# A change to a kernel

A Trainium2 kernel in raw Bass. Each change is traced through the code before it is run; then its result is given, and at the end why.

## The inputs

From the reference program:

~~~python
kernel_name = 'mk_cond_seq_d1_seqx_r4_b30a02'
~~~

The reference program's inputs, by name, type and shape:

~~~text
x: float32 [2, 1024, 256]
cond_1024: float32 [2, 256]
L0_cond_norm1_w: float32 [256]
L0_cond_film1_w: float32 [256, 512]
L0_cond_film1_b: float32 [512]
L0_cond_q_w: float32 [256, 256]
L0_cond_q_b: float32 [256]
L0_cond_k_w: float32 [256, 256]
L0_cond_k_b: float32 [256]
L0_cond_v_w: float32 [256, 256]
L0_cond_v_b: float32 [256]
L0_cond_proj_w: float32 [256, 256]
L0_cond_proj_b: float32 [256]
L0_cond_norm2_w: float32 [256]
L0_cond_film2_w: float32 [256, 512]
L0_cond_film2_b: float32 [512]
L0_cond_mlp_w1: float32 [256, 1024]
L0_cond_mlp_b1: float32 [1024]
L0_cond_mlp_w2: float32 [1024, 256]
L0_cond_mlp_b2: float32 [256]
~~~

## The kernel

This version passes the check below. Parts that the changes do not touch are left out, as marked.

~~~python
from contextlib import ExitStack
import concourse.bass as bass
from concourse import mybir
F32 = mybir.dt.float32
F32R = mybir.dt.float32r
ALU = mybir.AluOpType
ACT = mybir.ActivationFunctionType
AX_X = mybir.AxisListType.X
ds = bass.ds
P = 128
HI, LO = 0, 1
PASSES = [(LO, HI), (HI, LO), (HI, HI)]
EPS = 1e-6
NORM, FB, VB, B1 = (0, 8), (2, 10), 6, 14
NVEC = 22
def film_block_kernel(nc, x, vectors, rows, qk_weights, vp_weights, k_w, film1_wT, film2_wT, out_bias,
                      mlp_w1, mlp_w2, out):
    B, N, D = x.shape
    H = mlp_w1.shape[2]
    DT = D // P
    HT = H // P
    KT = N // P
    TILES = B * KT
    GT = 4
    GW = GT * P
    GROUPS = TILES // GT
    SCALE = float(D) ** -0.5
    LAG = 4
    EARLY = 4
    Q = 32
    QT = P // Q
    VW = D + 2
    assert (B, D, GROUPS, TILES % 2, GW) == (2, 256, 4, 0, 512)
    KW = D + 2
    ctx = ExitStack()
    with ctx:
        def sb(name, shape, dt=F32):
            return ctx.enter_context(nc.sbuf_tensor(name, shape, dt))
        def sem(name):
            return ctx.enter_context(nc.semaphore(name))
        psum = ctx.enter_context(nc.psum_tensor("psum", [P, 8, 512], F32))
        x_rows = sb("x_rows", [P, TILES, D])
        hT = sb("hT", [P, 2, DT, B * N], F32R)
        G_all = sb("G_all", [P, TILES, 2, DT, P], F32R)
        V_all = sb("V_all", [P, TILES, 2, D], F32R)
# ... lines 46 to 51 left out
        keys_first = sb("keys_first", [P, 2, QT, KT, Q])
        crossing = nc.dram_tensor("crossing", [TILES, P, N], F32)
        rows_crossing = nc.dram_tensor("rows_crossing", [GROUPS, P, GT * D], F32)
        xn = sb("xn", [P, GT, D])
        h_full = sb("h_full", [P, DT, GW])
        ident = sb("ident", [P, P])
        vcol = sb("vcol", [P, NVEC])
        add_row = sb("add_row", [P, 2, D])
        coef = sb("coef", [P, 2, B, 2 * DT])
        film_sum = sb("film_sum", [P, 2, B, 2 * DT])
        small = sb("small", [P, 8])
        sumsq = sb("sumsq", [P, 2 * TILES])
        meansq = sb("meansq", [P, 2 * TILES])
# ... lines 65 to 71 left out
        at = [0]
        def weight(width):
            part = raw[:, at[0]:at[0] + DT * width]
            at[0] += DT * width
            return part.rearrange("p (t n) -> p t n", t=DT)
        qk_raw, wvT, wp = weight(D + KW), weight(D), weight(D)
        wqT, wkT = qk_raw[:, :, 0:D], qk_raw[:, :, D:]
        QK_END, VP_END = DT * (D + KW), at[0]
        film_wT = [weight(2 * D).rearrange("p t n -> p (t n)").rearrange("p (k d) -> p k d", d=D) for _ in range(2)]
        cond_rows = [keys_first[:, 0, :, :, :].rearrange("p a k n -> p (a k n)")[:, 0:B * D].rearrange(
            "p (r n) -> p r n", n=D), xn[:, 0:B, :]]
        turned = [turned_even[:, :], raw[:, VP_END:VP_END + N]]
        w1_raw, w2_raw = raw[:, 0:DT * H], raw[:, 0:HT * D]
        turned_rows = raw[:, 0:GT * D]
        columns_first = raw[:, GT * D:2 * GT * D].rearrange("p (a d j n) -> p a d j n", a=QT, d=DT, j=GT)
        flat_probs = probs[:, :, :].rearrange("p a n -> p (a n)")
        bv_wide = flat_probs[:, 0:DT * P].rearrange("p (t n) -> p t n", t=DT)
        wk = flat_probs[:, 256:256 + DT * D].rearrange("p (t n) -> p t n", t=DT)
        bias_rows = flat_probs[:, 768:768 + 2 * D].rearrange("p (r n) -> p r n", n=D)
        gelu_full = flat_probs[:, 0:1024].rearrange("p (a n) -> p a n", a=2)
        gelu = G_all[:, :, :, :, :].rearrange("p t a d n -> p (t a d n)").rearrange(
            "p (m a n) -> p m a n", m=HT, a=2)
# ... lines 94 to 98 left out
        w2_parts = w2[:, :, :, :].rearrange("p t a n -> p a t n")
        def bank(i, w=512):
            return psum[:, i, 0:w]
        vec_in, wvp_in, rows_in, w1_in = map(sem, ("vec_in", "wvp_in", "rows_in", "w1_in"))
        w2_in = [sem(f"w2_in{n}") for n in range(4)]
        wqk_in = [sem(f"wqk_in{e}") for e in range(DT)]
        film_in = [sem("film1_in"), sem("film2_in")]
# ... lines 106 to 110 left out
        half_added = sem("half_added")
        rows_turned, rows_out, columns_in = sem("rows_turned"), sem("rows_out"), sem("columns_in")
        zeroed, ident_ready, ones_ready = sem("zeroed"), sem("ident_ready"), sem("ones_ready")
        k_in, wide_in, film_sums = sem("k_in"), sem("wide_in"), sem("film_sums")
        shift_ready, coef_ready = sem("shift_ready"), sem("coef_ready")
        qk_done, qk_hi, qk_ready = sem("qk_done"), sem("qk_hi"), sem("qk_ready")
        vp_done, vp_hi, vp_ready = sem("vp_done"), sem("vp_hi"), sem("vp_ready")
        bias_ready = sem("bias_ready")
        wide_ready, addrow_done, addrow_ready = sem("wide_ready"), sem("addrow_done"), sem("addrow_ready")
# ... lines 120 to 122 left out
        xT_done, h_done, h_hi, h_ready = sem("xT_done"), sem("h_done"), sem("h_hi"), sem("h_ready")
        G_done, G_hi, G_ready = sem("G_done"), sem("G_hi"), sem("G_ready")
        V_done, V_hi, V_ready = sem("V_done"), sem("V_hi"), sem("V_ready")
# ... lines 126 to 130 left out
        key_terms, bias2_added, bias_scaled = map(sem, ("key_terms", "bias2_added", "bias_scaled"))
# ... lines 132 to 137 left out
        def _(sp):
            def load(dst, src, done):
                sp.dma_start(dst, src).then_inc(done, 16)
            def load_x(g):
                b, t = divmod(g * GT, KT)
                load(x_rows[:, g * GT:(g + 1) * GT, :], x_v[:, b, t:t + GT, :], x_in[g])
            load(x_rows[:, 0:GT // 2, :], x_v[:, 0, 0:GT // 2, :], x_half_in)
            load(x_rows[:, GT // 2:GT, :], x_v[:, 0, GT // 2:GT, :], x_in[0])
            for e in range(DT):
                load(qk_raw[:, e, :], qk_weights[:, e, :], wqk_in[e])
            load(vcol[:, :], vectors, vec_in)
            load(cond_rows[0], rows[0:B, :].partition_broadcast(P), wide_in)
            load(film_wT[0], film1_wT, film_in[0])
            load(raw[:, QK_END:VP_END], vp_weights, wvp_in)
            load_x(1)
            load(wk, k_w, k_in)
            load(bias_rows[:, :, :], rows[B:B + 2, :].partition_broadcast(P), k_in)
            load(add_row[:, :, :], out_bias.partition_broadcast(P), rows_in)
            load_x(2)
            load_x(3)
            load(film_wT[1], film2_wT, film_in[1])
            sp.wait_ge(addrow_done, 1)
            load(w1_raw.rearrange("p (t n) -> p t n", t=DT), mlp_w1, w1_in)
            sp.wait_ge(coef_ready, B)
            sp.wait_ge(xT_done, GROUPS)
            load(cond_rows[1], rows[0:B, :].partition_broadcast(P), wide_in)
            for t in range(TILES):
                if 5 <= t < 9:
                    sp.wait_ge(mlp_ready, t - 4)
                    load(w2_raw[:, (t - 5) * 512:(t - 4) * 512].rearrange("p (t n) -> p t n", n=D),
                         mlp_w2[:, (t - 5) * 2:(t - 4) * 2, :], w2_in[t - 5])
                sp.wait_ge(turned_out[t % 2], 16 * (t // 2 + 1))
                if t >= 2:
                    sp.wait_ge(probsT_ready, t - 1)
                for q in range(QT):
                    sp.dma_start(
# ... lines 174 to 176 left out
            def cross_rows(g):
                sp.wait_ge(rows_turned, g)
                sp.dma_start(rows_crossing[g, :, :], turned_rows).then_inc(rows_out, 16)
                sp.wait_ge(rows_out, 16 * g)
                sp.wait_ge(h_done, DT * (GROUPS + g))
                for q in range(QT):
                    sp.dma_start(
                        columns_first[q * Q:(q + 1) * Q, :, :, :, :].rearrange("p a d j n -> p a (d j n)"),
                        rows_crossing[g, :, q * GT * DT * Q:(q + 1) * GT * DT * Q].rearrange("(a p) n -> p a n", p=Q),
                    ).then_inc(columns_in, 16)
            def store_rows(g):
                b, first = divmod(g * GT, KT)
                for j, end in ((0, 2), (2, 3), (3, 4)) if g == GROUPS - 1 else ((0, 2), (2, 4)):
                    sp.wait_ge(rows_done, TILES + g * GT + end)
                    sp.dma_start(out_v[:, b, first + j:first + end, :],
                                 x_rows[:, g * GT + j:g * GT + end, :]).then_inc(stored, 16)
# ... lines 193 to 196 left out
            for g in range(1, GROUPS):
                store_rows(g)
            sp.wait_ge(stored, 16 * (TILES // 2 + 1))
        @block.gpsimd
        def _(pool):
            pool.memset(ident[:, :], 0.0).then_inc(zeroed, 1)
            pool.memset(power[:, :], -0.5).then_inc(ones_ready, 1)
            pool.wait_ge(zeroed, 1)
            pool.affine_select(out=ident[:, :], in_=ident[:, :], compare_op=ALU.not_equal, fill=1.0,
                               base=0, pattern=[[-1, P]], channel_multiplier=1).then_inc(ident_ready, 1)
            pool.wait_ge(ones_ready, 1)
            def inverse_rms(n):
                cols = ds(n * GT, GT)
                pool.wait_ge(sq_done, n + 1)
                if n < GROUPS:
                    pool.wait_ge(dve_sq_done, n + 1)
                pool.tensor_scalar(meansq[:, cols], sumsq[:, cols], 1.0 / D, EPS, ALU.mult, ALU.add
                                   ).then_inc(mean_done, 1)
                pool.wait_ge(mean_done, n + 1)
                pool.tensor_tensor(rstd[:, cols], meansq[:, cols], power[:, :], ALU.pow).then_inc(rstd_done, 1)
            def high_columns(n, g):
                for d in range(DT):
                    pool.wait_ge(h_done, n * DT + d + 1)
                    pool.tensor_scalar(hT[:, HI, d, g * GW:(g + 1) * GW], h_full[:, d, :], 1.0, 0.0, ALU.mult, ALU.add
                                       ).then_inc(h_hi, 1)
            def normed_rows(n, tiles):
                pool.wait_ge(rstd_done, n + 1)
                for j in tiles:
                    t = n * GT + j
                    pool.tensor_scalar(xn[:, j, :], x_rows[:, t, :], rstd[:, t:t + 1], 0.0, ALU.mult, ALU.add
                                       ).then_inc(xn_done, 1)
            inverse_rms(0)
            normed_rows(0, range(GT // 2, GT))
            pool.wait_ge(vec_in, 16)
            pool.wait_ge(ident_ready, 1)
            for d in range(DT):
                pool.tensor_scalar(bv_wide[:, d, :], ident[:, :], 0.0, vcol[:, VB + d:VB + d + 1], ALU.mult, ALU.add
                                   ).then_inc(wide_ready, 1)
            for g in range(1, GROUPS):
                if g > 2:
                    inverse_rms(g)
                high_columns(g - 1, g - 1)
                if g <= 2:
                    inverse_rms(g)
                pool.wait_ge(xT_done, g)
                normed_rows(g, range(GT if g > 1 else GT - 1))
            high_columns(GROUPS - 1, GROUPS - 1)
            def split_weights(src, dst, chunk, first):
                pool.tensor_scalar(dst[:, HI], src, 1.0, 0.0, ALU.mult, ALU.add).then_inc(mlp_hi, 1)
                pool.wait_ge(mlp_hi, first + chunk + 1)
                pool.tensor_tensor(dst[:, LO], src, dst[:, HI].bitcast(F32), ALU.subtract).then_inc(mlp_ready, 1)
            def split_w1(chunk):
                s = slice(chunk * 512, chunk * 512 + 512)
                split_weights(w1_raw[:, s], w1_flat[:, :, s], chunk, 0)
            def split_w2(chunk):
                tiles = slice(2 * chunk, 2 * chunk + 2)
                split_weights(w2_raw.rearrange("p (t n) -> p t n", n=D)[:, tiles, :], w2_parts[:, :, tiles, :], chunk, 4)
            def second_bias(t):
                row = x_rows[:, ds(t, 1), :].rearrange("p t n -> p (t n)")
                pool.tensor_tensor(row, row, add_row[:, 1, :], ALU.add).then_inc(bias2_added, 1)
            pool.wait_ge(addrow_ready, 1)
            pool.wait_ge(xn_done, TILES)
# ... lines 259 to 286 left out
        def _(act):
            def squares(g, tiles=GT):
                act.wait_ge(x_in[g] if g > 0 else x_half_in, 16)
                for j in range(tiles):
                    t = g * GT + j
                    last = act.activation(V_all[:, t, 0, :], x_rows[:, t, :], ACT.Square,
                                          accum_out=sumsq[:, t:t + 1])
                last.then_inc(sq_done, 1)
            def columns(n, which, b, first=0):
                act.wait_ge(xT_done, n + 1)
                for d in range(DT):
                    act.activation(h_full[:, d, :], bank(first + d), ACT.Identity, bias=coef[:, which, b, DT + d],
                                   scale=coef[:, which, b, d]).then_inc(h_done, 1)
            def high_G(g):
                for d in range(DT):
                    act.wait_ge(G_done, DT * g + d + 1)
                    act.activation(G_all[:, g * GT:(g + 1) * GT, HI, d, :],
                                   bank(2 + d).rearrange("p (t n) -> p t n", t=GT), ACT.Identity,
                                   bias=small[:, d:d + 1]).then_inc(G_hi, 1)
            def high_V(g, tiles=range(GT)):
                for j in tiles:
                    act.wait_ge(V_done, GT * g + j + 1)
                    act.copy(V_all[:, g * GT + j, HI, :], bank(4 + j, D)).then_inc(V_hi, 1)
            squares(0, GT // 2)
            for i in range(DT):
                act.wait_ge(qk_done, i + 1)
                act.activation(qk_w[:, HI, i, :], bank(4 + i, D), ACT.Copy, scale=SCALE).then_inc(qk_hi, 1)
                act.activation(vp_w[:, HI, i, D:VW], bank(4 + i)[:, D:VW], ACT.Copy, scale=SCALE).then_inc(qk_hi, 1)
            act.wait_ge(coef_ready, 1)
            columns(0, 0, slice(0, 1))
            squares(1, GT // 2)
            act.wait_ge(vp_done, 1)
            act.copy(vp_w[:, HI, :, 0:D], bank(6).rearrange("p (t n) -> p t n", t=DT)).then_inc(vp_hi, 1)
            squares(2, GT // 2)
            act.wait_ge(bias_scaled, 1)
            high_G(0)
            for g in range(1, GROUPS):
                act.wait_ge(h_ready, DT * g)
                act.wait_ge(coef_ready, g // 2 + 1)
                columns(g, 0, slice(g // 2, g // 2 + 1))
                high_V(g - 1)
# ... lines 328 to 330 left out
            def exp(t):
                parity = t % 2
                act.wait_ge(exp_bias_ready, t + 1)
                if t >= 2:
                    act.wait_ge(blocks_turned, t - 1)
                act.activation(probs[:, parity, :], psum[:, 2 * parity:2 * parity + 2, :].rearrange("p a n -> p (a n)"),
                               ACT.Exp, bias=exp_bias[:, t:t + 1], scale=1.0,
                               accum_out=row_sum[:, t:t + 1]).then_inc(exp_done, 1)
            def crossed_hi(t):
                act.wait_ge(keys_in[t % 2], 16 * QT * (t // 2 + 1))
                if t == 0:
                    act.wait_ge(V_done, TILES)
                if t >= 2:
                    act.wait_ge(attn_done, t - 1)
                act.copy(probsT[:, t % 2, HI, :, :].rearrange("p k (a n) -> p k a n", n=Q),
                         keys_first[:, t % 2, :, :, :].rearrange("p a k n -> p k a n")).then_inc(probsT_hi, 1)
            def store_turned(t):
                act.wait_ge(blocks_turned, t + 1)
                act.dma_start(crossing[t, :, :], turned[t % 2]).then_inc(turned_out[t % 2], 16)
            def squares_after(g, tiles=range(GT), place=lambda j: xn[:, j, :]):
                act.wait_ge(rows_done, g * GT + GT)
                if g <= 1:
# ... lines 353 to 407 left out
            def mlp(g):
                for m in range(0 if g else EARLY, HT):
                    gelu_tile(g, m, g > 0)
                    if m == 5 and g + 1 < GROUPS:
                        columns_after(g + 1)
                    if m == 6 and g + 2 < GROUPS:
                        squares_after(g + 2)
            for g in range(GROUPS):
                mlp(g)
        @block.vector
        def _(dve):
            def film_products(f, b, place, parts=range(2 * DT)):
                for k in parts:
                    dve.tensor_tensor_reduce(place(b * 2 * DT + k), film_wT[f][:, k, :], cond_rows[f][:, b, :], 1.0, 0.0,
                                             ALU.mult, ALU.add, film_sum[:, f, b, k:k + 1]).then_inc(film_sums, 1)
            def coefficients(f, b):
                n = f * B + b + 1
                dve.wait_ge(film_sums, 2 * DT * n)
                if n == 1:
                    dve.wait_ge(vec_in, 16)
                dve.tensor_tensor(coef[:, f, b, :], film_sum[:, f, b, :], vcol[:, FB[f]:FB[f] + 2 * DT], ALU.add
                                  ).then_inc(shift_ready, 1)
                dve.wait_ge(shift_ready, n)
                dve.scalar_tensor_tensor(out=coef[:, f, b, 0:DT], in0=coef[:, f, b, 0:DT], scalar=1.0,
                                         in1=vcol[:, NORM[f]:NORM[f] + DT], op0=ALU.add, op1=ALU.mult
                                         ).then_inc(coef_ready, 1)
            def normed_rows(n, t, tiles=range(GT)):
                dve.wait_ge(rstd_done, n + 1)
                for j in tiles:
                    dve.tensor_scalar(xn[:, j, :], x_rows[:, ds(t + j, 1), :].rearrange("p t n -> p (t n)"),
                                      rstd[:, ds(n * GT + j, 1)], None, ALU.mult).then_inc(xn_done, 1)
            def turn_rows(g):
                dve.wait_ge(xn_done, TILES + GT * (g + 1))
                dve.wait_ge(mlp_ready, 8)
                if g > 1:
                    dve.wait_ge(rows_out, 16 * (g - 1))
                dve.transpose(turned_rows.rearrange("p (q d j n) -> p d j q n", q=QT, d=DT, j=GT),
                              xn[:, :, :].rearrange("p j (d q n) -> p d j q n", d=DT, q=QT)).then_inc(rows_turned, 1)
            def squares(g):
                dve.wait_ge(x_in[g], 16)
                for t in range(g * GT + GT // 2, (g + 1) * GT):
                    last = dve.tensor_tensor_reduce(V_all[:, t, 0, :], x_rows[:, t, :], x_rows[:, t, :], 1.0, 0.0,
                                                    ALU.mult, ALU.add, sumsq[:, t:t + 1])
                last.then_inc(dve_sq_done, 1)
            def low_columns(n, tokens, parts=range(DT)):
                for d in parts:
                    dve.wait_ge(h_hi, n * DT + (d + 1))
                    dve.tensor_tensor(hT[:, LO, d, tokens], h_full[:, d, :], hT[:, HI, d, tokens].bitcast(F32),
                                      ALU.subtract).then_inc(h_ready, 1)
            def g_place(part):
                return lambda n: G_all[:, n, part, :, :].rearrange("p t n -> p (t n)")
            squares(0)
            normed_rows(0, 0, range(GT // 2))
            dve.wait_ge(wide_in, 16)
            dve.wait_ge(film_in[0], 16)
            film_products(0, 0, g_place(LO))
            coefficients(0, 0)
            for i in range(DT):
                dve.wait_ge(qk_hi, 2 * i + 2)
                for w, cols in ((qk_w[:, :, i, :], slice(0, D)), (vp_w[:, :, i, D:VW], slice(D, VW))):
                    dve.scalar_tensor_tensor(out=w[:, LO, :], in0=bank(4 + i)[:, cols], scalar=SCALE,
                                             in1=w[:, HI, :].bitcast(F32), op0=ALU.mult, op1=ALU.subtract
                                             ).then_inc(qk_ready, 1)
            squares(1)
            low_columns(0, slice(0, GW))
            dve.wait_ge(k_in, 32)
            bq, bk = bias_rows[:, 0, :], bias_rows[:, 1, :]
            for n, (a, b) in enumerate([(wk[:, j, :], bq) for j in range(DT)] + [(bk, bq)]):
                dve.tensor_tensor_reduce(g_place(HI)(n), a, b, 1.0, 0.0,
                                         ALU.mult, ALU.add, small[:, n:n + 1]).then_inc(bias_ready, 1)
            dve.wait_ge(vp_hi, 1)
            dve.tensor_tensor(vp_w[:, LO, :, 0:D], bank(6).rearrange("p (t n) -> p t n", t=DT),
                              vp_w[:, HI, :, 0:D].bitcast(F32), ALU.subtract).then_inc(vp_ready, 1)
            dve.wait_ge(xT_done, 1)
            normed_rows(1, GT, range(GT - 1, GT))
            dve.wait_ge(addrow_done, 1)
            dve.wait_ge(rows_in, 16)
            dve.tensor_tensor(add_row[:, 0, :], bank(7, D), add_row[:, 0, :], ALU.add).then_inc(addrow_ready, 1)
            dve.wait_ge(bias_ready, DT + 1)
            dve.tensor_scalar(small[:, 0:DT + 1], small[:, 0:DT + 1], SCALE, None, ALU.mult).then_inc(bias_scaled, 1)
            dve.wait_ge(bias_scaled, 1)
            def low_G(g):
                for d in range(DT):
                    dve.wait_ge(G_hi, DT * g + d + 1)
                    dve.scalar_tensor_tensor(out=G_all[:, g * GT:(g + 1) * GT, LO, d, :],
                                             in0=bank(2 + d).rearrange("p (t n) -> p t n", t=GT),
                                             scalar=small[:, d:d + 1],
                                             in1=G_all[:, g * GT:(g + 1) * GT, HI, d, :].bitcast(F32),
                                             op0=ALU.add, op1=ALU.subtract).then_inc(G_ready, 1)
            def low_V(g, tiles=range(GT)):
                for j in tiles:
                    t = g * GT + j
                    dve.wait_ge(V_hi, t + 1)
                    dve.tensor_tensor(V_all[:, t, LO, :], bank(4 + j, D), V_all[:, t, HI, :].bitcast(F32),
                                      ALU.subtract).then_inc(V_ready, 1)
            def group_terms(g):
                dve.tensor_scalar(key_term[:, g * GT:(g + 1) * GT], psum[:, 4:8, D:D + 1].rearrange("p a n -> p (a n)"),
                                  small[:, 2:3], None, ALU.add).then_inc(key_terms, 1)
            def late_place(n):
                return V_all[:, TILES - GT + n % GT, LO, :]
            film_products(0, 1, late_place)
            coefficients(0, 1)
            squares(2)
            low_G(0)
            for g in range(1, GROUPS):
                low_columns(g, slice(g * GW, (g + 1) * GW))
                low_V(g - 1)
                group_terms(g - 1)
                if g == 1:
                    squares(3)
                low_G(g)
            def row_maximum(t):
                col, parity = slice(t, t + 1), t % 2
                dve.wait_ge(scores_done, t + 1)
                dve.reduce_max(row_max[:, col], psum[:, 2 * parity:2 * parity + 2, :].rearrange("p a n -> p (a n)"),
                               AX_X, negate=True).then_inc(max_done, 1)
                dve.wait_ge(max_done, t + 1)
                dve.tensor_scalar(exp_bias[:, col], row_max[:, col], key_term[:, col], key_term[:, col],
                                  ALU.subtract, ALU.add).then_inc(exp_bias_ready, 1)
            def turn_blocks(t):
                dve.wait_ge(exp_done, t + 1)
                if t >= 2:
                    dve.wait_ge(turned_out[t % 2], 16 * (t // 2))
                dve.transpose(turned[t % 2].rearrange("p (q k n) -> p k q n", q=QT, k=KT),
                              probs[:, t % 2, :].rearrange("p (k q n) -> p k q n", k=KT, q=QT)
                              ).then_inc(blocks_turned, 1)
            def crossed_lo(t):
                dve.wait_ge(probsT_hi, t + 1)
                hi, lo = (probsT[:, t % 2, part, :, :].rearrange("p k (a n) -> p k a n", n=Q) for part in (HI, LO))
                dve.tensor_tensor(lo, keys_first[:, t % 2, :, :, :].rearrange("p a k n -> p k a n"),
                                  hi.bitcast(F32), ALU.subtract).then_inc(probsT_ready, 1)
            def add_attention(t):
                col = slice(t, t + 1)
                dve.wait_ge(attn_done, t + 1)
                dve.reciprocal(row_inv[:, col], row_sum[:, col]).then_inc(inv_done, 1)
                dve.wait_ge(inv_done, t + 1)
                dve.wait_ge(residual_ready, t + 1)
                dve.scalar_tensor_tensor(out=x_rows[:, t, :], in0=bank(6 + t % 2, D), scalar=row_inv[:, col],
                                         in1=x_rows[:, t, :], op0=ALU.mult, op1=ALU.add).then_inc(rows_done, 1)
            for t in range(TILES):
                if 2 <= t < LAG:
# ... lines 549 to 561 left out
                    turn_blocks(t)
                if t >= LAG:
                    add_attention(t - LAG)
                if LAG <= t < LAG + 2 * DT * B:
                    b, k = divmod(t - LAG, 2 * DT)
                    if t == LAG:
                        dve.wait_ge(film_in[1], 16)
                        dve.wait_ge(wide_in, 32)
                    film_products(1, b, lambda n: h_full[:, 0, 0:D], (k,))
                    if k == 2 * DT - 1:
                        coefficients(1, b)
                if t in (TILES - 5, TILES - 4):
                    normed_rows(GROUPS, 0, range(2) if t == TILES - 5 else range(2, GT))
                if t == TILES - 1:
# ... lines 576 to 582 left out
            def gelu_low(g, m):
                n = g * HT + m
                dve.wait_ge(gelu_done, n * 2 + 2)
                dve.tensor_tensor(gelu[:, m, LO, :], gelu_full[:, m % 2, :], gelu[:, m, HI, :].bitcast(F32),
                                  ALU.subtract).then_inc(gelu_ready, 1)
# ... lines 588 to 596 left out
            def finished_rows(g):
                for j in range(GT):
                    dve.wait_ge(mlp_done, g * GT + (j + 1))
                    dve.wait_ge(bias2_added, g * GT + (j + 1))
                    row = x_rows[:, g * GT + j, :]
                    if g < GROUPS - 1:
                        dve.tensor_tensor(row, bank(4 + j)[:, D:2 * D], row, ALU.add).then_inc(half_added, 1)
                        dve.wait_ge(half_added, g * GT + (j + 1))
                    dve.tensor_tensor(row, bank(4 + j, D), row, ALU.add).then_inc(rows_done, 1)
            def mlp(g):
                for m in range(0 if g else EARLY, HT):
                    gelu_low(g, m)
                    if m == 0 and g + 1 < GROUPS:
                        turn_rows(g + 1)
                    if m == 0:
                        finished_rows(g - 1)
                    if m == 6 and g + 1 < GROUPS:
                        low_columns(g + (GROUPS + 1), slice(g * GW + GW, g * GW + 2 * GW))
                    if m == HT - 1 and g + 2 < GROUPS:
                        normed_rows(g + (GROUPS + 2), g * GT + 2 * GT)
# ... lines 617 to 620 left out
        def _(pe):
            def transpose_rows(n, first=0):
                pe.wait_ge(xn_done, n * GT + GT)
                for d in range(DT):
                    for j in range(GT):
                        last = pe.transpose(bank(first + d)[:, j * P:(j + 1) * P], xn[:, j, d * P:(d + 1) * P], ident[:, :])
                last.then_inc(xT_done, 1)
            def split_matmul(dst, stationary, moving, tiles):
                n = len(tiles) * len(PASSES)
                for a, b in PASSES:
                    for k in tiles:
                        n -= 1
                        last = pe.matmul(dst, stationary(a, k), moving(b, k),
                                         start=(n == len(tiles) * len(PASSES) - 1), stop=(n == 0))
                return last
            def project_g(g):
                if g > 0:
                    pe.wait_ge(G_ready, DT * g)
                s = slice(g * GW, (g + 1) * GW)
                pe.wait_ge(h_hi, DT * (g + 1))
                for j in range(DT):
                    for k in range(DT):
                        pe.matmul(bank(2 + j), qk_w[:, LO, k, j * P:(j + 1) * P], hT[:, HI, k, s],
                                  start=(k == 0), stop=False)
                pe.wait_ge(h_ready, DT * (g + 1))
                for j in range(DT):
                    for part in (LO, HI):
                        for k in range(DT):
                            last = pe.matmul(bank(2 + j), qk_w[:, HI, k, j * P:(j + 1) * P], hT[:, part, k, s],
                                             start=False, stop=(part == HI and k == DT - 1))
                    last.then_inc(G_done, 1)
            def project_v(g, tiles=range(GT)):
                for j in tiles:
                    if g > 0:
                        pe.wait_ge(V_ready, GT * (g - 1) + j + 1)
                        if j == 0:
                            pe.wait_ge(key_terms, g)
                    t = g * GT + j
                    split_matmul(bank(4 + j, VW), lambda a, k: hT[:, a, k, t * P:(t + 1) * P],
                                 lambda b, k: vp_w[:, b, k, :], range(DT)).then_inc(V_done, 1)
            for e in range(DT):
                pe.wait_ge(wqk_in[e], 16)
                for i in range(DT):
                    last = pe.matmul(bank(4 + i, KW), wqT[:, e, i * P:(i + 1) * P], wkT[:, e, :],
                                     start=(e == 0), stop=(e == DT - 1))
                    if e == DT - 1:
                        last.then_inc(qk_done, 1)
            pe.wait_ge(ident_ready, 1)
            transpose_rows(0)
            pe.wait_ge(wvp_in, 16)
            for i in range(DT):
                for e in range(DT):
                    last = pe.matmul(bank(6)[:, i * D:(i + 1) * D], wvT[:, e, i * P:(i + 1) * P], wp[:, e, :],
                                     start=(e == 0), stop=(e == DT - 1))
            last.then_inc(vp_done, 1)
            pe.wait_ge(wide_ready, DT)
            for e in range(DT):
                last = pe.matmul(bank(7, D), bv_wide[:, e, :], wp[:, e, :], start=(e == 0), stop=(e == DT - 1))
            last.then_inc(addrow_done, 1)
            def scores(t):
                if t >= 2:
                    pe.wait_ge(exp_done, t - 1)
                for half in range(2):
                    keys = slice(t // KT * N + half * 512, t // KT * N + half * 512 + 512)
                    last = split_matmul(bank(2 * (t % 2) + half), lambda a, k: G_all[:, t, a, k, :],
                                        lambda s, k: hT[:, s, k, keys], range(DT))
                last.then_inc(scores_done, 1)
            def attention(t):
                pe.wait_ge(probsT_ready, t + 1)
                if t == 0:
                    pe.wait_ge(key_terms, GROUPS)
                    pe.wait_ge(V_ready, TILES)
                if t >= 2:
                    pe.wait_ge(rows_done, t - 1)
                n = 0
                for k in range(KT):
                    for a, s in PASSES:
                        last = pe.matmul(bank(6 + t % 2, D), probsT[:, t % 2, a, k, :], V_all[:, t // KT * KT + k, s, :],
                                         start=(n == 0), stop=(n == KT * len(PASSES) - 1))
                        n += 1
                last.then_inc(attn_done, 1)
            pe.wait_ge(qk_ready, 2 * DT)
            for g in range(GROUPS):
                project_g(g)
                if g + 1 < GROUPS:
                    pe.wait_ge(h_done, DT * (g + 1))
                    transpose_rows(g + 1)
                else:
# ... lines 709 to 719 left out
            project_v(GROUPS - 1, range(2, GT))
            for t in range(3, TILES):
                scores(t)
                if t >= LAG:
                    attention(t - LAG)
                if t == TILES - 3:
                    transpose_rows(GROUPS, 4)
            def hidden(g, m, before=True):
                n = g * HT + m
                if before:
                    pe.wait_ge(gelu_done, n * 2 - 2)
                split_matmul(bank(2 + m % 2), lambda a, k: w1[:, a, k, m * P:(m + 1) * P],
                             lambda b, k: hT[:, b, k, ds(g * GW, GW)], range(DT)).then_inc(hidden_done, 1)
            def project_hidden(g, m, before=True):
                pe.wait_ge(gelu_ready, g * HT + (m + 1))
                for j in range(GT):
# ... lines 736 to 749 left out
                    if m == HT - 1:
                        last.then_inc(mlp_done, 1)
            def mlp(g, before):
                for m in range(HT):
                    if before or m >= EARLY:
                        if m == 0:
                            pe.wait_ge(h_ready, g * DT + DT * (GROUPS + 1))
                        hidden(g, m)
                    if m >= 2:
                        project_hidden(g, m - 2, before)
                    elif before:
                        project_hidden(g - 1, HT - 2 + m)
# ... lines 762 to 776 left out
def laid_out(x, cond_1024, **w):
    import numpy as np
    w = {k.removeprefix("L0_cond_"): np.asarray(v) for k, v in w.items()}
    def by_partition(a):
        return np.ascontiguousarray(a.reshape(-1, P, a.shape[1]).transpose(1, 0, 2))
    def side_by_side(*arrays):
        return np.ascontiguousarray(np.concatenate([by_partition(a).reshape(P, -1) for a in arrays], axis=1))
    wk_bk = np.concatenate([w["k_w"].T, w["k_b"].reshape(-1, 1), w["k_b"].reshape(-1, 1)], axis=1)
    vectors = [w[n] for n in ("norm1_w", "film1_b", "v_b", "norm2_w", "film2_b", "mlp_b1")]
    vectors = np.concatenate([v.reshape(-1, P) for v in vectors], axis=0)
    return {
        "x": np.ascontiguousarray(x),
        "vectors": np.ascontiguousarray(vectors.T),
        "rows": np.concatenate([np.asarray(cond_1024), w["q_b"][None], w["k_b"][None]], axis=0),
        "qk_weights": by_partition(np.concatenate([w["q_w"].T, wk_bk], axis=1)),
        "vp_weights": side_by_side(w["v_w"].T, w["proj_w"]),
        "k_w": by_partition(w["k_w"]),
        "film1_wT": by_partition(w["film1_w"].T),
        "film2_wT": by_partition(w["film2_w"].T),
        "out_bias": np.stack([w["proj_b"], w["mlp_b2"]]),
        "mlp_w1": by_partition(w["mlp_w1"]),
        "mlp_w2": by_partition(w["mlp_w2"]),
    }
def kernel(**inputs):
# ... lines 801 to 805 left out
    for name, a in laid_out(**inputs).items():
        arrays[f"in_{name}_dram"] = a
        args.append(nc.dram_tensor(f"in_{name}_dram", a.shape, _mybir.dt.from_np(a.dtype), kind="ExternalInput").ap())
    shape = arrays["in_x_dram"].shape
    args.append(nc.dram_tensor("out_0_dram", shape, _mybir.dt.float32, kind="ExternalOutput").ap())
# ... lines 811 to 814 left out
~~~

## The check

Each version is built for the chip and then run in the instruction-level simulator with its race detector on. The run must end, and the outputs must be finite and agree with the reference within bounds. A version can fail by a data race, a semaphore race, a deadlock, NaN or inf, wrong values, a read of memory that it has not written, or a refusal by the build. The simulator fills memory that was never written with NaN and refuses most reads of bytes that still belong to an earlier tile. The race detector takes semaphore waits and drains, with what follows from them, as order. Queue order serves between TensorE's matmuls and transposes, except in the row-tile case below; on another engine it does not order a compute instruction's write after an earlier compute instruction's read, whatever the distance. It also counts as data races, when nothing orders them, two engines on one PSUM bank and 32-partition quadrant, reads included; two matmuls from different row tiles of one tiling mode into one bank and quadrant; and two Pool instructions in which different Q7 cores both read or both write the same 16 partitions, the cores being counted from each operand's start partition. A wait on an engine's compute instruction covers its earlier compute instructions. Most reads of SBUF or PSUM bytes last written under another tensor's name are refused, padding included.

## Change 1, to the kernel above

~~~diff
--- before.py
+++ after.py
@@ -12,8 +12,10 @@
 PASSES = [(LO, HI), (HI, LO), (HI, HI)]
 EPS = 1e-6
 NORM, FB, VB, B1 = (0, 8), (2, 10), 6, 14
-NVEC = 22
-def film_block_kernel(nc, x, vectors, rows, qk_weights, vp_weights, k_w, film1_wT, film2_wT, out_bias,
+COND, QB, KB = 22, 26, 28
+NVEC = 30
+FILM_AT, BIAS_AT = (320, 328), 384
+def film_block_kernel(nc, x, vectors, qk_weights, vp_weights, film1_w, film2_w, out_bias,
                       mlp_w1, mlp_w2, out):
     B, N, D = x.shape
     H = mlp_w1.shape[2]
@@ -27,6 +29,7 @@
     SCALE = float(D) ** -0.5
     LAG = 4
     EARLY = 4
+    WARM = 24
     Q = 32
     QT = P // Q
     VW = D + 2
@@ -58,7 +61,7 @@
         vcol = sb("vcol", [P, NVEC])
         add_row = sb("add_row", [P, 2, D])
         coef = sb("coef", [P, 2, B, 2 * DT])
-        film_sum = sb("film_sum", [P, 2, B, 2 * DT])
+        bias_pair = sb("bias_pair", [P, DT])
         small = sb("small", [P, 8])
         sumsq = sb("sumsq", [P, 2 * TILES])
         meansq = sb("meansq", [P, 2 * TILES])
@@ -77,17 +80,14 @@
         qk_raw, wvT, wp = weight(D + KW), weight(D), weight(D)
         wqT, wkT = qk_raw[:, :, 0:D], qk_raw[:, :, D:]
         QK_END, VP_END = DT * (D + KW), at[0]
-        film_wT = [weight(2 * D).rearrange("p t n -> p (t n)").rearrange("p (k d) -> p k d", d=D) for _ in range(2)]
-        cond_rows = [keys_first[:, 0, :, :, :].rearrange("p a k n -> p (a k n)")[:, 0:B * D].rearrange(
-            "p (r n) -> p r n", n=D), xn[:, 0:B, :]]
+        film_w = [weight(2 * D) for _ in range(2)]
         turned = [turned_even[:, :], raw[:, VP_END:VP_END + N]]
         w1_raw, w2_raw = raw[:, 0:DT * H], raw[:, 0:HT * D]
         turned_rows = raw[:, 0:GT * D]
         columns_first = raw[:, GT * D:2 * GT * D].rearrange("p (a d j n) -> p a d j n", a=QT, d=DT, j=GT)
         flat_probs = probs[:, :, :].rearrange("p a n -> p (a n)")
         bv_wide = flat_probs[:, 0:DT * P].rearrange("p (t n) -> p t n", t=DT)
-        wk = flat_probs[:, 256:256 + DT * D].rearrange("p (t n) -> p t n", t=DT)
-        bias_rows = flat_probs[:, 768:768 + 2 * D].rearrange("p (r n) -> p r n", n=D)
+        ones = flat_probs[:, 256:256 + P]
         gelu_full = flat_probs[:, 0:1024].rearrange("p (a n) -> p a n", a=2)
         gelu = G_all[:, :, :, :, :].rearrange("p t a d n -> p (t a d n)").rearrange(
             "p (m a n) -> p m a n", m=HT, a=2)
@@ -111,7 +111,7 @@
         half_added = sem("half_added")
         rows_turned, rows_out, columns_in = sem("rows_turned"), sem("rows_out"), sem("columns_in")
         zeroed, ident_ready, ones_ready = sem("zeroed"), sem("ident_ready"), sem("ones_ready")
-        k_in, wide_in, film_sums = sem("k_in"), sem("wide_in"), sem("film_sums")
+        ones_set, film_done, bias_paired = sem("ones_set"), sem("film_done"), sem("bias_paired")
         shift_ready, coef_ready = sem("shift_ready"), sem("coef_ready")
         qk_done, qk_hi, qk_ready = sem("qk_done"), sem("qk_hi"), sem("qk_ready")
         vp_done, vp_hi, vp_ready = sem("vp_done"), sem("vp_hi"), sem("vp_ready")
@@ -143,24 +143,18 @@
                 load(x_rows[:, g * GT:(g + 1) * GT, :], x_v[:, b, t:t + GT, :], x_in[g])
             load(x_rows[:, 0:GT // 2, :], x_v[:, 0, 0:GT // 2, :], x_half_in)
             load(x_rows[:, GT // 2:GT, :], x_v[:, 0, GT // 2:GT, :], x_in[0])
+            load(vcol[:, :], vectors, vec_in)
+            load(film_w[0], film1_w, film_in[0])
             for e in range(DT):
                 load(qk_raw[:, e, :], qk_weights[:, e, :], wqk_in[e])
-            load(vcol[:, :], vectors, vec_in)
-            load(cond_rows[0], rows[0:B, :].partition_broadcast(P), wide_in)
-            load(film_wT[0], film1_wT, film_in[0])
+            load_x(1)
             load(raw[:, QK_END:VP_END], vp_weights, wvp_in)
-            load_x(1)
-            load(wk, k_w, k_in)
-            load(bias_rows[:, :, :], rows[B:B + 2, :].partition_broadcast(P), k_in)
+            load_x(2)
             load(add_row[:, :, :], out_bias.partition_broadcast(P), rows_in)
-            load_x(2)
             load_x(3)
-            load(film_wT[1], film2_wT, film_in[1])
+            load(film_w[1], film2_w, film_in[1])
             sp.wait_ge(addrow_done, 1)
             load(w1_raw.rearrange("p (t n) -> p t n", t=DT), mlp_w1, w1_in)
-            sp.wait_ge(coef_ready, B)
-            sp.wait_ge(xT_done, GROUPS)
-            load(cond_rows[1], rows[0:B, :].partition_broadcast(P), wide_in)
             for t in range(TILES):
                 if 5 <= t < 9:
                     sp.wait_ge(mlp_ready, t - 4)
@@ -204,6 +198,7 @@
             pool.wait_ge(zeroed, 1)
             pool.affine_select(out=ident[:, :], in_=ident[:, :], compare_op=ALU.not_equal, fill=1.0,
                                base=0, pattern=[[-1, P]], channel_multiplier=1).then_inc(ident_ready, 1)
+            pool.memset(ones, 1.0).then_inc(ones_set, 1)
             pool.wait_ge(ones_ready, 1)
             def inverse_rms(n):
                 cols = ds(n * GT, GT)
@@ -239,7 +234,7 @@
                 if g <= 2:
                     inverse_rms(g)
                 pool.wait_ge(xT_done, g)
-                normed_rows(g, range(GT if g > 1 else GT - 1))
+                normed_rows(g, range(GT if g > 2 else GT // 2))
             high_columns(GROUPS - 1, GROUPS - 1)
             def split_weights(src, dst, chunk, first):
                 pool.tensor_scalar(dst[:, HI], src, 1.0, 0.0, ALU.mult, ALU.add).then_inc(mlp_hi, 1)
@@ -308,13 +303,13 @@
                     act.wait_ge(V_done, GT * g + j + 1)
                     act.copy(V_all[:, g * GT + j, HI, :], bank(4 + j, D)).then_inc(V_hi, 1)
             squares(0, GT // 2)
+            act.wait_ge(coef_ready, 1)
+            columns(0, 0, slice(0, 1))
             for i in range(DT):
                 act.wait_ge(qk_done, i + 1)
                 act.activation(qk_w[:, HI, i, :], bank(4 + i, D), ACT.Copy, scale=SCALE).then_inc(qk_hi, 1)
                 act.activation(vp_w[:, HI, i, D:VW], bank(4 + i)[:, D:VW], ACT.Copy, scale=SCALE).then_inc(qk_hi, 1)
-            act.wait_ge(coef_ready, 1)
-            columns(0, 0, slice(0, 1))
-            squares(1, GT // 2)
+            squares(1, 1)
             act.wait_ge(vp_done, 1)
             act.copy(vp_w[:, HI, :, 0:D], bank(6).rearrange("p (t n) -> p t n", t=DT)).then_inc(vp_hi, 1)
             squares(2, GT // 2)
@@ -416,16 +411,11 @@
                 mlp(g)
         @block.vector
         def _(dve):
-            def film_products(f, b, place, parts=range(2 * DT)):
-                for k in parts:
-                    dve.tensor_tensor_reduce(place(b * 2 * DT + k), film_wT[f][:, k, :], cond_rows[f][:, b, :], 1.0, 0.0,
-                                             ALU.mult, ALU.add, film_sum[:, f, b, k:k + 1]).then_inc(film_sums, 1)
             def coefficients(f, b):
                 n = f * B + b + 1
-                dve.wait_ge(film_sums, 2 * DT * n)
-                if n == 1:
-                    dve.wait_ge(vec_in, 16)
-                dve.tensor_tensor(coef[:, f, b, :], film_sum[:, f, b, :], vcol[:, FB[f]:FB[f] + 2 * DT], ALU.add
+                dve.wait_ge(film_done, f + 1)
+                sums = psum[:, 7, FILM_AT[f]:FILM_AT[f] + 2 * DT * B].rearrange("p (m r) -> p r m", r=B)
+                dve.tensor_tensor(coef[:, f, b, :], sums[:, b, :], vcol[:, FB[f]:FB[f] + 2 * DT], ALU.add
                                   ).then_inc(shift_ready, 1)
                 dve.wait_ge(shift_ready, n)
                 dve.scalar_tensor_tensor(out=coef[:, f, b, 0:DT], in0=coef[:, f, b, 0:DT], scalar=1.0,
@@ -443,9 +433,9 @@
                     dve.wait_ge(rows_out, 16 * (g - 1))
                 dve.transpose(turned_rows.rearrange("p (q d j n) -> p d j q n", q=QT, d=DT, j=GT),
                               xn[:, :, :].rearrange("p j (d q n) -> p d j q n", d=DT, q=QT)).then_inc(rows_turned, 1)
-            def squares(g):
+            def squares(g, first=GT // 2):
                 dve.wait_ge(x_in[g], 16)
-                for t in range(g * GT + GT // 2, (g + 1) * GT):
+                for t in range(g * GT + first, (g + 1) * GT):
                     last = dve.tensor_tensor_reduce(V_all[:, t, 0, :], x_rows[:, t, :], x_rows[:, t, :], 1.0, 0.0,
                                                     ALU.mult, ALU.add, sumsq[:, t:t + 1])
                 last.then_inc(dve_sq_done, 1)
@@ -454,37 +444,32 @@
                     dve.wait_ge(h_hi, n * DT + (d + 1))
                     dve.tensor_tensor(hT[:, LO, d, tokens], h_full[:, d, :], hT[:, HI, d, tokens].bitcast(F32),
                                       ALU.subtract).then_inc(h_ready, 1)
-            def g_place(part):
-                return lambda n: G_all[:, n, part, :, :].rearrange("p t n -> p (t n)")
             squares(0)
             normed_rows(0, 0, range(GT // 2))
-            dve.wait_ge(wide_in, 16)
-            dve.wait_ge(film_in[0], 16)
-            film_products(0, 0, g_place(LO))
+            dve.wait_ge(vec_in, 16)
+            dve.tensor_tensor(bias_pair[:, :], vcol[:, QB:QB + DT], vcol[:, KB:KB + DT], ALU.mult).then_inc(bias_paired, 1)
             coefficients(0, 0)
+            coefficients(0, 1)
+            squares(1, 1)
             for i in range(DT):
                 dve.wait_ge(qk_hi, 2 * i + 2)
                 for w, cols in ((qk_w[:, :, i, :], slice(0, D)), (vp_w[:, :, i, D:VW], slice(D, VW))):
                     dve.scalar_tensor_tensor(out=w[:, LO, :], in0=bank(4 + i)[:, cols], scalar=SCALE,
                                              in1=w[:, HI, :].bitcast(F32), op0=ALU.mult, op1=ALU.subtract
                                              ).then_inc(qk_ready, 1)
-            squares(1)
             low_columns(0, slice(0, GW))
-            dve.wait_ge(k_in, 32)
-            bq, bk = bias_rows[:, 0, :], bias_rows[:, 1, :]
-            for n, (a, b) in enumerate([(wk[:, j, :], bq) for j in range(DT)] + [(bk, bq)]):
-                dve.tensor_tensor_reduce(g_place(HI)(n), a, b, 1.0, 0.0,
-                                         ALU.mult, ALU.add, small[:, n:n + 1]).then_inc(bias_ready, 1)
+            dve.wait_ge(bias_ready, 1)
+            dve.tensor_scalar(small[:, 0:DT + 1], psum[:, 7, BIAS_AT:BIAS_AT + DT + 1], SCALE, None, ALU.mult
+                              ).then_inc(bias_scaled, 1)
+            dve.wait_ge(xT_done, 1)
+            normed_rows(1, GT, range(GT // 2, GT))
             dve.wait_ge(vp_hi, 1)
             dve.tensor_tensor(vp_w[:, LO, :, 0:D], bank(6).rearrange("p (t n) -> p t n", t=DT),
                               vp_w[:, HI, :, 0:D].bitcast(F32), ALU.subtract).then_inc(vp_ready, 1)
-            dve.wait_ge(xT_done, 1)
-            normed_rows(1, GT, range(GT - 1, GT))
+            squares(2)
             dve.wait_ge(addrow_done, 1)
             dve.wait_ge(rows_in, 16)
             dve.tensor_tensor(add_row[:, 0, :], bank(7, D), add_row[:, 0, :], ALU.add).then_inc(addrow_ready, 1)
-            dve.wait_ge(bias_ready, DT + 1)
-            dve.tensor_scalar(small[:, 0:DT + 1], small[:, 0:DT + 1], SCALE, None, ALU.mult).then_inc(bias_scaled, 1)
             dve.wait_ge(bias_scaled, 1)
             def low_G(g):
                 for d in range(DT):
@@ -503,17 +488,14 @@
             def group_terms(g):
                 dve.tensor_scalar(key_term[:, g * GT:(g + 1) * GT], psum[:, 4:8, D:D + 1].rearrange("p a n -> p (a n)"),
                                   small[:, 2:3], None, ALU.add).then_inc(key_terms, 1)
-            def late_place(n):
-                return V_all[:, TILES - GT + n % GT, LO, :]
-            film_products(0, 1, late_place)
-            coefficients(0, 1)
-            squares(2)
             low_G(0)
             for g in range(1, GROUPS):
                 low_columns(g, slice(g * GW, (g + 1) * GW))
                 low_V(g - 1)
                 group_terms(g - 1)
                 if g == 1:
+                    dve.wait_ge(xT_done, 2)
+                    normed_rows(2, 2 * GT, range(GT // 2, GT))
                     squares(3)
                 low_G(g)
             def row_maximum(t):
@@ -562,14 +544,8 @@
                     turn_blocks(t)
                 if t >= LAG:
                     add_attention(t - LAG)
-                if LAG <= t < LAG + 2 * DT * B:
-                    b, k = divmod(t - LAG, 2 * DT)
-                    if t == LAG:
-                        dve.wait_ge(film_in[1], 16)
-                        dve.wait_ge(wide_in, 32)
-                    film_products(1, b, lambda n: h_full[:, 0, 0:D], (k,))
-                    if k == 2 * DT - 1:
-                        coefficients(1, b)
+                if t in (LAG, LAG + 1):
+                    coefficients(1, t - LAG)
                 if t in (TILES - 5, TILES - 4):
                     normed_rows(GROUPS, 0, range(2) if t == TILES - 5 else range(2, GT))
                 if t == TILES - 1:
@@ -658,7 +634,15 @@
                     t = g * GT + j
                     split_matmul(bank(4 + j, VW), lambda a, k: hT[:, a, k, t * P:(t + 1) * P],
                                  lambda b, k: vp_w[:, b, k, :], range(DT)).then_inc(V_done, 1)
-            for e in range(DT):
+            def film(f):
+                pe.wait_ge(film_in[f], 16)
+                for m in range(2 * DT):
+                    at = FILM_AT[f] + m * B
+                    for k in range(DT):
+                        last = pe.matmul(psum[:, 7, at:at + B], film_w[f][:, k, m * P:(m + 1) * P],
+                                         vcol[:, COND + k * B:COND + (k + 1) * B], start=(k == 0), stop=(k == DT - 1))
+                last.then_inc(film_done, 1)
+            def query_key(e):
                 pe.wait_ge(wqk_in[e], 16)
                 for i in range(DT):
                     last = pe.matmul(bank(4 + i, KW), wqT[:, e, i * P:(i + 1) * P], wkT[:, e, :],
@@ -666,17 +650,27 @@
                     if e == DT - 1:
                         last.then_inc(qk_done, 1)
             pe.wait_ge(ident_ready, 1)
+            for n in range(WARM):
+                pe.transpose(bank(n % 2)[:, 0:P], ident[:, :], ident[:, :])
+            pe.wait_ge(vec_in, 16)
+            film(0)
+            query_key(0)
             transpose_rows(0)
+            query_key(1)
             pe.wait_ge(wvp_in, 16)
             for i in range(DT):
                 for e in range(DT):
                     last = pe.matmul(bank(6)[:, i * D:(i + 1) * D], wvT[:, e, i * P:(i + 1) * P], wp[:, e, :],
                                      start=(e == 0), stop=(e == DT - 1))
             last.then_inc(vp_done, 1)
-            pe.wait_ge(wide_ready, DT)
-            for e in range(DT):
-                last = pe.matmul(bank(7, D), bv_wide[:, e, :], wp[:, e, :], start=(e == 0), stop=(e == DT - 1))
-            last.then_inc(addrow_done, 1)
+            pe.wait_ge(bias_paired, 1)
+            pe.wait_ge(ones_set, 1)
+            for j in range(DT + 1):
+                for e in range(DT):
+                    kw, qb = ((wkT[:, e, j * P:(j + 1) * P], vcol[:, QB + e:QB + e + 1]) if j < DT else
+                              (ones, bias_pair[:, e:e + 1]))
+                    last = pe.matmul(psum[:, 7, BIAS_AT + j:BIAS_AT + j + 1], kw, qb, start=(e == 0), stop=(e == DT - 1))
+            last.then_inc(bias_ready, 1)
             def scores(t):
                 if t >= 2:
                     pe.wait_ge(exp_done, t - 1)
@@ -702,6 +696,11 @@
             pe.wait_ge(qk_ready, 2 * DT)
             for g in range(GROUPS):
                 project_g(g)
+                if g == 0:
+                    pe.wait_ge(wide_ready, DT)
+                    for e in range(DT):
+                        last = pe.matmul(bank(7, D), bv_wide[:, e, :], wp[:, e, :], start=(e == 0), stop=(e == DT - 1))
+                    last.then_inc(addrow_done, 1)
                 if g + 1 < GROUPS:
                     pe.wait_ge(h_done, DT * (g + 1))
                     transpose_rows(g + 1)
@@ -720,6 +719,8 @@
             project_v(GROUPS - 1, range(2, GT))
             for t in range(3, TILES):
                 scores(t)
+                if t == LAG:
+                    film(1)
                 if t >= LAG:
                     attention(t - LAG)
                 if t == TILES - 3:
@@ -783,16 +784,15 @@
         return np.ascontiguousarray(np.concatenate([by_partition(a).reshape(P, -1) for a in arrays], axis=1))
     wk_bk = np.concatenate([w["k_w"].T, w["k_b"].reshape(-1, 1), w["k_b"].reshape(-1, 1)], axis=1)
     vectors = [w[n] for n in ("norm1_w", "film1_b", "v_b", "norm2_w", "film2_b", "mlp_b1")]
-    vectors = np.concatenate([v.reshape(-1, P) for v in vectors], axis=0)
+    cond_by_tile = np.asarray(cond_1024).reshape(2, -1, P).transpose(1, 0, 2)
+    vectors = np.concatenate([v.reshape(-1, P) for v in vectors + [cond_by_tile, w["q_b"], w["k_b"]]], axis=0)
     return {
         "x": np.ascontiguousarray(x),
         "vectors": np.ascontiguousarray(vectors.T),
-        "rows": np.concatenate([np.asarray(cond_1024), w["q_b"][None], w["k_b"][None]], axis=0),
         "qk_weights": by_partition(np.concatenate([w["q_w"].T, wk_bk], axis=1)),
         "vp_weights": side_by_side(w["v_w"].T, w["proj_w"]),
-        "k_w": by_partition(w["k_w"]),
-        "film1_wT": by_partition(w["film1_w"].T),
-        "film2_wT": by_partition(w["film2_w"].T),
+        "film1_w": by_partition(w["film1_w"]),
+        "film2_w": by_partition(w["film2_w"]),
         "out_bias": np.stack([w["proj_b"], w["mlp_b2"]]),
         "mlp_w1": by_partition(w["mlp_w1"]),
         "mlp_w2": by_partition(w["mlp_w2"]),
~~~

### Trace

1. The diff, hunk by hunk.
- Constants: `COND, QB, KB = 22, 26, 28`, `NVEC = 30`, `FILM_AT = (320, 328)`, `BIAS_AT = 384`, `WARM = 24`.
- `film_sum` becomes `bias_pair` [128, 2]; `film_w` keeps the `raw` ranges; `ones` is `flat_probs[:, 256:384]`.
- Semaphores `ones_set`, `film_done`, `bias_paired` replace `k_in`, `wide_in`, `film_sums`.
- SP: loads reordered; the `coef_ready` and `xT_done` waits go with the `cond_rows[1]` load.
- Pool: memset of `ones`; `normed_rows` of groups 1 and 2 shrinks to tiles 0 and 1.
- ACT: `columns(0)` moves before the qk copies; `squares(1, 1)`.
- DVE: `coefficients` reads bank 7, columns 320 to 335; `bias_pair`; `small` comes from bank 7, columns 384 to 386; more `normed_rows`; `squares(2)` moves before the `add_row` add.
- PE: `film`, `query_key`, warm-up transposes in banks 0 and 1, bias matmuls in bank 7; the addrow matmul moves after `project_g(0)`; `film(1)` follows `scores(4)`.
- Host: `vectors` gains cond, q_b and k_b.

2. Layout. The rows of `vectors` are 2+4+2+2+4+8 = 22, then `cond_by_tile` as (k, b) gives columns 22 to 25, q_b 26 to 27, k_b 28 to 29. `COND + k * B` selects tile k with both batches. `film` writes column `FILM_AT[f] + m*2 + b`, and `"p (m r) -> p r m"` reads it back per b. The bias matmul with `wkT[:, e, j*P:(j+1)*P]` contracts over the same index as `wqT` does in `query_key`, as the old `wk` times `bq` sum did. The values agree.

3. PSUM groups. `query_key(0)` opens banks 4 and 5; `transpose_rows(0)` between the halves touches banks 0 and 1 only, so the written-bits of 4 and 5 survive. In bank 7 each group of `film` and of the bias loop completes before the next `start`, which clears bits and leaves data. All operands are fp32 SBUF with PSUM output; each new DVE op has one PSUM input.

4. Bank 7, early. `coefficients(0, 0)` and `(0, 1)` wait `film_done >= 1`. Can the bias matmuls collide with those reads? PE waits `bias_paired >= 1`, which DVE raises before `coefficients`, so that wait does not cover them. Other routes: `transpose_rows(0)` waits `xn_done >= 4`, raised by DVE's `normed_rows(0, 0, ...)` and Pool's, all earlier than `coefficients`. `query_key(1)` waits `wqk_in[1]`, the vp matmuls wait `wvp_in`, and `ones_set` comes from Pool's start. The full list of PE waits between `film(0)` and the bias matmuls is `wqk_in[0]`, `xn_done 4`, `wqk_in[1]`, `wvp_in`, `bias_paired`, `ones_set`. None follows `shift_ready` or `coef_ready`.

5. The reverse order for the same pair. The DVE reads wait `film_done >= 1`, `vec_in` and `shift_ready`; `bias_ready` is waited on only later, before `tensor_scalar(small...)`. So the DVE reads of `psum[:, 7, 320:328]` and the PE writes of `psum[:, 7, 384:387]` are unordered both ways. Both span 128 partitions of bank 7. The Trainium skill, page "PSUM — Partial Sum Buffer", states that two engines collide on one bank and quadrant even at disjoint columns, and the check counts this as a data race. The pair lacks order on every schedule.

6. Does something stop the run earlier? Warm-up transposes wait `ident_ready`; banks 0 and 1 have no reader until `columns(0)` waits `xT_done >= 1`, which covers them. `film(0)` waits `vec_in` and `film_in[0]`. Pool's `normed_rows(0, 2..3)` needs `sq_done 1` and `dve_sq_done 1`, both unchanged. `xn_done` reaches exactly 4 before group 1, whose writers wait `xT_done >= 1`. The run reaches the bias matmuls.

7. The addrow matmul into bank 7, columns 0 to 255, after `project_g(0)`. That function waits `h_ready >= 2`, raised by `low_columns(0)`. The DVE read of `BIAS_AT` comes after `low_columns(0)`, and it raises `bias_scaled`, which PE does not wait on before the addrow matmul; `wide_ready` comes from Pool before its loop. `qk_ready >= 4` is also earlier on DVE. This is a second unordered pair on bank 7: DVE reads 384 to 386 while PE writes 0 to 255.

8. Progress around the moved addrow. DVE order: `low_columns(0)`, `bias_ready`, `normed_rows(1, GT, 2..3)` waiting `rstd_done >= 2`, the vp low part, `squares(2)`, then `addrow_done`. Pool g=1: `high_columns(0)`, `inverse_rms(1)` needing `sq_done 2` (ACT `squares(1, 1)`, after the qk copies) and `dve_sq_done 2` (`squares(1, 1)`, tiles 5 to 7). ACT covers tile 4, so `sumsq` 4 to 7 is complete. PE's addrow needs only `project_g(0)` and `wide_ready`. No cycle forms.

9. `xn_done` counts: group 1 gets 2 from Pool and 2 from DVE, total 8; group 2 likewise 12; group 3 gets 4 from Pool, 16. DVE's group 2 part sits after `low_V(0)` and waits `xT_done >= 2` and `rstd_done >= 3`; PE needs it at `transpose_rows(2)`. The position of `project_v(0)` is in lines left out and is not guessed at. Each group's writers wait `xT_done >= g`, so increments of two groups do not mix.

10. `film(1)` at t = 4 writes bank 7 columns 328 to 335, and `coefficients(1, b)` reads them at DVE trips 4 and 5. `attention(0)` uses bank 6; `attention(1)` writes bank 7 at PE trip 5 after `probsT_ready >= 2` only. Whether that increment follows `coefficients(1, 0)` and `(1, 1)` depends on where `crossed_lo` is called, in lines left out. This place stays open and comes much later.

11. Removed SP waits. `film_w[1]` lies beyond `turned[1] = raw[VP_END:VP_END + N]`, which overlaps `film_w[0]` only. `w1_raw` covers `raw[0:2048]`, holding `qk_raw` and the vp weights; its load waits `addrow_done`, which now follows all PE readers of them, the bias matmuls included. `ones` in `probs` is read before `exp(0)` writes there, ordered through `scores_done` and `exp_bias_ready`. `w2_raw` also ends at 2048, below `VP_END` = 2052.

12. Weighing. The first fault met is that of steps 4 and 5: the bias matmuls write bank 7 with no wait that follows DVE's reads in `coefficients(0, 0)` and `coefficients(0, 1)`, and it is missing on every schedule. The pair in step 7 comes second and is of the same kind; step 10 is only possible. Nothing printed points to a build refusal or a hang ahead of them. The forecast is a data race in the form of a PSUM bank conflict on bank 7.

Verdict before the run: it fails with a data race (chance of passing: 4 in 100).

### Result

The version failed with a data race.

~~~text
PsumBankConflict: PSUM bank conflict (core 0): PE WRITE(psum) and the earlier DVE READ(psum) both use PSUM bank 7, partitions 0-31, and nothing orders them: the earlier instruction is DVE instruction #10 and engine PE is only synchronized with DVE instructions through #7.
Prior Instruction I-794 : DVE TensorTensor wait:S[film_done]>=1 out=[dt.float32@coef_set+4:[[16, 128], [1, 4]]] in=[dt.float32@psum_set+3905:[[4096, 128], [2, 4]], dt.float32@vcol_set+2:[[30, 128], [1, 4]]] op=AluOpType.add  update:S[shift_ready]++1
Current Instruction I-1370 :  PE Matmult wait:S[ones_set]>=1 out=[dt.float32@psum_set+3968:[[4096, 128], [1, 1]]] in=[dt.float32@vcol_set+26:[[30, 128], [1, 1]], dt.float32@raw_set+256:[[4100, 128], [1, 128]]] start_tensor_calc=True stop_tensor_calc=False tile_size=(128, 128) tile_position=(0, 0) 
~~~

## Trying a fix

Steps 4 and 5 found this fault. PE I-1370, the first bias matmul at `BIAS_AT` (3968 = 7*512 + 384), meets DVE #10, I-794, the `coefficients` read at 3905 (321, b = 1); `bias_paired` reaches only #7. Needed: `shift_ready` 2, plus waits for steps 7 and 10 and before `film(1)`.

~~~diff
--- before.py
+++ after.py
@@ -665,4 +665,5 @@
             last.then_inc(vp_done, 1)
             pe.wait_ge(bias_paired, 1)
+            pe.wait_ge(shift_ready, B)
             pe.wait_ge(ones_set, 1)
             for j in range(DT + 1):
@@ -698,4 +699,5 @@
                 project_g(g)
                 if g == 0:
+                    pe.wait_ge(bias_scaled, 1)
                     pe.wait_ge(wide_ready, DT)
                     for e in range(DT):
@@ -721,5 +723,9 @@
                 scores(t)
                 if t == LAG:
+                    pe.wait_ge(key_terms, GROUPS)
+                    pe.wait_ge(V_ready, TILES)
                     film(1)
+                if t in (LAG + 1, LAG + 3):
+                    pe.wait_ge(shift_ready, B + 1 + (t - LAG) // 2)
                 if t >= LAG:
                     attention(t - LAG)
~~~

Each new PE wait follows the DVE read of bank 7 that the next write could meet. `shift_ready` 3 and 4 precede `attention(1)` and `attention(3)`; `coefficients(1, 1)` itself follows `attn_done` 2, so waiting for 4 before `attention(1)` would hang. `attention(0)` already needs `key_terms` and `V_ready`. The left-out lines remain the risk: the `add_row` read against `project_v(0)`, and a hang if trip 4 of DVE needs `attention(1)`. Both seem unlikely. Chance of passing: 83 in 100.

The patched version passed the check.

The patched version passed, so the bias matmuls now follow both `coefficients` reads; it was not run on a chip. The patch cures the fault and keeps the change. The `bias_scaled` wait and those around `film(1)` were not tested alone, and what the left-out lines order is not shown, so the runs do not show that each of these waits is needed. `pe.wait_ge(bias_paired, 1)` is now redundant.

## Why change 1 failed

The rule is in the check and the message: two engines on one bank and quadrant need an order, whatever their columns. Before the change these sums stayed in SBUF (`film_sum`, `small`), so no matmul into bank 7 could meet them.

A chip is exposed too. The Trainium skill, page "PSUM — Partial Sum Buffer", states that such accesses, when they overlap in time, raise `PSUM_COLLISION` even at disjoint columns, and that the colliding read mostly gets wrong data.

The trace in hindsight. Steps 4 and 5 decided it. Step 3 is wrong in one detail that does not touch the verdict: not every new DVE op has a PSUM input, since the `bias_pair` product reads both inputs from `vcol` in SBUF.

Steps 9 and 10 left points open on left-out lines (the place of `project_v(0)` and of `crossed_lo`). The failing run stopped earlier and settled neither, nor step 7. The patched version orders the pair of step 7 and passed.

Step 10 pairs `attention(1)` with `coefficients(1, 1)`, but the printed `add_attention(1)` waits for `attn_done` 2 ahead of that read. The later write to test against it is `attention(3)`, whose `rows_done` wait of 2 does not cover the read. Step 10 also did not test `film(1)` against `low_V` and `group_terms`, two of the earlier readers of bank 7; `film(1)` was issued before the `V_ready` and `key_terms` waits in `attention(0)`. The patch adds waits for these pairs. No run met them without the waits, and whether they were already ordered for the last group depends on lines left out.

To carry over. When a change packs small matmul results into spare columns of a PSUM bank, list every PE write and every DVE or ACT access to that bank. For each pair on different engines that shares a 32-partition quadrant of the bank, DVE with ACT included, find the waits that make the later access follow the earlier one; disjoint columns give no protection.
